# A change to a kernel

A Trainium2 kernel in raw Bass. Each change is traced through the code before it is run; then its result is given, and at the end why.

## The inputs

From the reference program:

~~~python
kernel_name = 'mk_xattn_ffn_d2_seqx_r4_843b65'
~~~

The reference program's inputs, by name, type and shape:

~~~text
x: float32 [2, 512, 256]
ctx_1024: float32 [2, 1024, 256]
fside_Bx16xSxS2_0: float32 [2, 16, 512, 1024]
fside_SxS2_0: float32 [512, 1024]
mask_1x1xSxS2_bk1: bool [1, 1, 512, 1024]
mask_BxS2_bf0: bool [2, 1024]
L0_xattn_Wq: float32 [256, 256]
L0_xattn_bq: float32 [256]
L0_xattn_Wk: float32 [256, 256]
L0_xattn_bk: float32 [256]
L0_xattn_Wv: float32 [256, 256]
L0_xattn_bv: float32 [256]
L0_xattn_Wo: float32 [256, 256]
L0_xattn_bo: float32 [256]
L0_ffn_router_w: float32 [256, 8]
L0_ffn_w0_kernel: float32 [8, 256, 1368]
L0_ffn_w1_kernel: float32 [8, 256, 1368]
L0_ffn_wo_kernel: float32 [8, 1368, 256]
L1_xattn_Wq: float32 [256, 256]
L1_xattn_bq: float32 [256]
L1_xattn_Wk: float32 [256, 256]
L1_xattn_bk: float32 [256]
L1_xattn_Wv: float32 [256, 256]
L1_xattn_bv: float32 [256]
L1_xattn_Wo: float32 [256, 256]
L1_xattn_bo: float32 [256]
L1_ffn_conf_w: float32 [8, 256]
L1_ffn_conf_b: float32 [8]
L1_ffn_gate_w: float32 [8, 1024, 256]
L1_ffn_up_w: float32 [8, 1024, 256]
L1_ffn_down_w: float32 [8, 256, 1024]
L1_ffn_wealth: float32 [8]
~~~

## The kernel

This version passes the check below. Parts that the changes do not touch are left out, as marked.

~~~python
from contextlib import ExitStack, contextmanager
import concourse.bass as bass
# ... lines 3 to 9 stand in the diff
ALU = mybir.AluOpType
ACT = mybir.ActivationFunctionType
AX = mybir.AxisListType
P = 128
B, SQ, SK, D = 2, 512, 1024, 256
NH, DH = 16, 16
TOK = B * SQ
NT = TOK // P
DT = D // P
QT = SQ // P
KT = SK // P
HG = 4
NG = NH // HG
# ... lines 23 to 25 left out
BIG = float(2.0 ** 100)
# ... lines 27 to 29 left out
STACK = 6 * DH
PADROW = STACK
# ... lines 32 to 35 left out
class Prog:
    def __init__(self, nc, t):
        self.nc, self.t, self.sems = nc, t, []
    def sem(self, name):
        s = self.nc.alloc_semaphore(name=name)
        self.sems.append(s)
        return s
# ... lines 43 to 51 left out
    def sb(self, ctx, name, shape, dt):
        return ctx.enter_context(self.nc.sbuf_tensor(name, shape, dt))
    def banks(self, ctx, name, n):
        return ctx.enter_context(self.nc.psum_tensor(name, [P, n, 512], F32))
def setup(pr, m):
    nc, t = pr.nc, pr.t
    with pr.stage() as c:
        ctxT = pr.sb(c, "ctxT", [P, DT, B * SK], F32)
# ... lines 60 to 65 left out
        parts = pr.sb(c, "k_parts", [P, 3, DT, B * SK], BF16)
        vals1 = pr.sb(c, "vals1", [P, B * KT, D], F32)
        mrow = pr.sb(c, "mask_rows", [P, QT, SK // 4], U32)
        mcol = pr.sb(c, "mask_cols", [P, KT, SQ // 4], U32)
# ... lines 70 to 72 left out
        x_in, init = pr.sem("x_in"), pr.sem("stack_init")
        w_in = [pr.sem(f"wkv_in{l}") for l in range(2)]
        ctx_in = [pr.sem(f"ctx_in{i}") for i in range(4)]
        id_zero, id_done, const_done = pr.sem("id_zero"), pr.sem("id_done"), pr.sem("const_done")
        k_ready, k_full, k_hi = pr.sem("k_ready"), pr.sem("k_full_done"), pr.sem("k_hi_done")
        k_rest, k_mid, k_lo = pr.sem("k_rest_done"), pr.sem("k_mid_done"), pr.sem("k_lo_done")
        v_ready, v_done, v_out, m_in, s_mask = (pr.sem(x) for x in ("v_ready", "v_done", "v_out", "m_in", "s_mask"))
        k_out = [pr.sem(f"k_out{u}") for u in range(2 * DT)]
        CH = B * SK // 512
        NK = DT * CH
        NV = B * KT
# ... lines 84 to 86 left out
        with nc.Block() as block:
            @block.sync
            def _(sp):
                for l in range(2):
                    sp.dma_start(wk[:, l], t[f"wkT{l}"].rearrange("(t p) n -> p t n", p=P)).then_inc(w_in[l], 16)
                    sp.dma_start(bk[:, l], t[f"bk{l}"]).then_inc(w_in[l], 16)
                    if l == 0:
                        for i in range(4):
                            cols = slice(i * 512, (i + 1) * 512)
                            sp.dma_start(ctxT[:, :, cols],
                                         t["ctxT"][:, cols].rearrange("(t p) n -> p t n", p=P)).then_inc(ctx_in[i], 16)
                    sp.dma_start(wv[:, l], t[f"wvT{l}"].rearrange("(t p) n -> p t n", p=P)).then_inc(w_in[l], 16)
                    sp.dma_start(bv[:, l], t[f"bv{l}"].partition_broadcast(P)).then_inc(w_in[l], 16)
                    if l == 0:
                        sp.dma_start(mrow[:], t["mask"].rearrange("(t p) k -> p t k", p=P)).then_inc(m_in, 16)
                        sp.dma_start(mcol[:], t["maskT"].rearrange("(t p) k -> p t k", p=P)).then_inc(m_in, 16)
                sp.dma_start(pr.x[:], t["x"].rearrange("(t p) d -> p t d", p=P)).then_inc(x_in, 16)
                for l in range(2):
                    for dt in range(DT):
# ... lines 106 to 109 left out
                        for part in range(3):
                            sp.dma_start(t["k_scr"][l, part, dt * P:(dt + 1) * P, :],
                                         parts[:, part, dt]).then_inc(k_out[u], 16)
# ... lines 113 to 119 left out
            def _(pool):
                nc.gpsimd.memset(pr.ident[:], 0.0).then_inc(id_zero, 1)
                nc.gpsimd.memset(pr.lower[:], 1.0).then_inc(id_zero, 1)
                nc.gpsimd.memset(pr.ones[:], 1.0).then_inc(id_zero, 1)
                pool.wait_ge(id_zero, 3)
                nc.gpsimd.affine_select(out=pr.ident[:], in_=pr.ident[:], compare_op=ALU.not_equal, fill=1.0,
                                        base=0, pattern=[[-1, P]], channel_multiplier=1).then_inc(id_done, 1)
                nc.gpsimd.affine_select(out=pr.lower[:], in_=pr.lower[:], compare_op=ALU.is_gt, fill=0.0,
# ... lines 128 to 134 stand in the diff
                               allow_small_or_imprecise_dtypes=True).then_inc(const_done, 1)
                nc.gpsimd.memset(pr.V[0][:], 1.0).then_inc(const_done, 1)
                nc.gpsimd.memset(pr.V[1][:], 1.0).then_inc(const_done, 1)
                pool.wait_ge(const_done, 4)
                stack_ones(pr, pool, init)
                pool.wait_ge(m_in, 32)
                nc.gpsimd.tensor_scalar(m.bias_hi[:], mcol[:].bitcast(U8), -BIG, None, ALU.mult).then_inc(s_mask, 1)
# ... lines 142 to 148 stand in the diff
                    pe.wait_ge(w_in[l], 64)
                    for r in range(NK):
                        n = l * NK + r
                        _, dt, ch = tile_of(n)
# ... lines 153 to 169 left out
            def _(act):
                def middle(n):
                    l, dt, ch = tile_of(n)
                    act.wait_ge(k_rest, n + 1)
                    nc.scalar.activation(parts[:, 1, dt, ch * 512:(ch + 1) * 512], rest[:, n % 2],
                                         ACT.Copy).then_inc(k_mid, 1)
# ... lines 176 to 193 left out
            def _(dve):
                def low(n):
                    l, dt, ch = tile_of(n)
                    dve.wait_ge(k_mid, n + 1)
                    nc.vector.tensor_tensor(parts[:, 2, dt, ch * 512:(ch + 1) * 512], rest[:, n % 2],
                                            parts[:, 1, dt, ch * 512:(ch + 1) * 512],
                                            ALU.subtract).then_inc(k_lo, 1)
                for l in range(2):
                    for r in range(NK):
# ... lines 203 to 208 left out
                        nc.vector.tensor_tensor(rest[:, n % 2], full[:, n % 2],
                                                parts[:, 0, dt, ch * 512:(ch + 1) * 512],
                                                ALU.subtract).then_inc(k_rest, 1)
# ... lines 212 to 215 left out
                    for r in range(NV):
                        n = l * NV + r
                        dve.wait_ge(v_ready, n + 1)
                        nc.vector.tensor_tensor(vals[l][:, r], vps[:, n % 4, 0:D], bv[:, l],
                                                ALU.add).then_inc(v_done, 1)
class NormSteps:
    def __init__(self, pr, c, tag):
        self.pr, self.tag = pr, tag
# ... lines 224 to 231 left out
    def vector(self, dve):
        nc, pr = self.pr.nc, self.pr
# ... lines 234 to 245 left out
        nc.vector.tensor_scalar(self.root[:], self.root[:], -0.5, 1.5, ALU.mult, ALU.add).then_inc(self.s_rstd, 1)
# ... lines 247 to 249 left out
        for i in range(NT):
            nc.vector.tensor_scalar(pr.y[:, i], pr.x[:, i], self.mv[:, i, 0:1], self.rstd[:, i:i + 1],
                                    ALU.subtract, ALU.mult).then_inc(self.s_y, 1)
    def pool(self, pool):
        pool.wait_ge(self.s_mv, NT)
        self.pr.nc.gpsimd.tensor_scalar(self.var[:], self.mv[:, :, 1], EPS, None, ALU.add).then_inc(self.s_var, 1)
    def tensor(self, pe, ps):
        for j in range(NT // 2):
# ... lines 258 to 260 left out
            for i in range(2):
                for k in range(DT):
                    mm = pe.transpose(ps[:, j % 2, (k * 2 + i) * P:(k * 2 + i + 1) * P],
                                      self.pr.y[:, 2 * j + i, k * P:(k + 1) * P], self.pr.ident[:])
            mm.then_inc(self.s_tr, 1)
    def scalar(self, act, ps):
        act.wait_ge(self.s_var, 1)
        self.pr.nc.scalar.activation(self.root[:], self.var[:], ACT.Sqrt).then_inc(self.s_root, 1)
        for j in range(NT // 2):
            act.wait_ge(self.s_tr, j + 1)
            self.pr.nc.scalar.activation(self.pr.yT[:, :, 2 * j * P:2 * (j + 1) * P],
                                         ps[:, j % 2].rearrange("p (k n) -> p k n", k=DT),
                                         ACT.Copy).then_inc(self.s_yT, 1)
def k_stack(pr, sp, l, m, i, b):
    for r in range(6):
        sp.dma_start(pr.K[b][r * DH:(r + 1) * DH, bass.ds(i % 2, 1)].rearrange("d o h k -> d (o h) k"),
                     pr.t["k_scr"][l, K_PARTS[r], bass.ds(i * (HG * DH), HG * DH), b * SK:(b + 1) * SK]
                     .rearrange("(h d) k -> d h k", h=HG)).then_inc(m.load[b], 16)
def q_stack(pr, sp, l, m, i, b):
    for r in range(6):
        sp.dma_start(pr.Q[b][r * DH:(r + 1) * DH, bass.ds(i % 2, 1)].rearrange("d o h k -> d (o h) k"),
                     pr.t["q_scr"][l, Q_PARTS[r], bass.ds(i * (HG * DH), HG * DH), b * SQ:(b + 1) * SQ]
                     .rearrange("(h d) k -> d h k", h=HG)).then_inc(m.load[b], 16)
def stack_ones(pr, pool, done):
    n = 0
    for X, rows, value in ((pr.K, slice(STACK, ROWS), 1.0), (pr.Q, slice(STACK, ROWS), 1.0),
                           (pr.K, slice(PADROW, PADROW + 1), 0.0)):
        for b in range(B):
# ... lines 289 to 291 left out
def prepare_attention(pr, c, l, m):
    nc, t = pr.nc, pr.t
    with pr.stage() as c:
# ... lines 295 to 302 left out
        qps = pr.banks(c, f"q_ps{l}", 4)
        if l == 1:
            padin = pr.sb(c, "pad_in", [1, B * SK // 4], U32)
            padbf = pr.sb(c, "pad_bf", [1, B, SK], BF16)
# ... lines 307 to 314 stand in the diff
            @block.sync
            def _(sp):
# ... lines 317 to 329 stand in the diff
                    sp.wait_ge(q_hi, CH * (dt + 1))
                    sp.wait_ge(q_mid, CH * (dt + 1))
                    sp.wait_ge(q_lo, CH * (dt + 1))
                    for part in range(3):
                        sp.dma_start(t["q_scr"][l, part, dt * P:(dt + 1) * P, :], parts[:, part, dt]).then_inc(q_out, 16)
                sp.wait_ge(q_out, 16 * 3 * DT)
# ... lines 336 to 358 stand in the diff
                pe.wait_ge(w_in, 32)
                pe.wait_ge(norm.s_yT, NT // 2)
                for n in range(NQ):
                    dt, ch = divmod(n, CH)
# ... lines 363 to 367 left out
            def _(act):
                def middle(n):
                    dt, ch = divmod(n, CH)
                    act.wait_ge(q_rest, n + 1)
                    nc.scalar.activation(parts[:, 1, dt, ch * 512:(ch + 1) * 512], rest[:, n % 2],
                                         ACT.Copy).then_inc(q_mid, 1)
                norm.scalar(act, tps)
                act.wait_ge(w_in, 32)
                nc.scalar.activation(bq4[:], bq[:], ACT.Copy, scale=0.25).then_inc(b4, 1)
                act.wait_ge(b4, 1)
                for n in range(NQ):
# ... lines 379 to 382 left out
                    nc.scalar.activation(full[:, n % 2], qps[:, n % 4], ACT.Identity, bias=bq4[:, dt:dt + 1],
                                         scale=0.25).then_inc(q_full, 1)
                    nc.scalar.activation(parts[:, 0, dt, ch * 512:(ch + 1) * 512], qps[:, n % 4], ACT.Identity,
                                         bias=bq4[:, dt:dt + 1], scale=0.25).then_inc(q_hi, 1)
# ... lines 387 to 395 stand in the diff
                    dt, ch = divmod(n, CH)
                    dve.wait_ge(q_mid, n + 1)
                    nc.vector.tensor_tensor(parts[:, 2, dt, ch * 512:(ch + 1) * 512], rest[:, n % 2],
                                            parts[:, 1, dt, ch * 512:(ch + 1) * 512], ALU.subtract).then_inc(q_lo, 1)
                norm.vector(dve)
                for n in range(NQ):
# ... lines 402 to 404 left out
                    if n >= 2:
                        dve.wait_ge(q_lo, n - 1)
                    nc.vector.tensor_tensor(rest[:, n % 2], full[:, n % 2],
                                            parts[:, 0, dt, ch * 512:(ch + 1) * 512], ALU.subtract).then_inc(q_rest, 1)
# ... lines 409 to 419 stand in the diff
    nc, t = pr.nc, pr.t
    with pr.stage() as c:
        K, Q, V, load = pr.K, pr.Q, pr.V, m.load
        prob = pr.sb(c, f"prob{l}", [P, 2, HG, SQ], F32)
        junk = pr.sb(c, f"junk{l}", [P, 2, 512], F32)
        mx = pr.sb(c, f"mx{l}", [P, 2, HG, QT, 2], F32)
# ... lines 426 to 428 left out
        s_ps = pr.banks(c, f"s_ps{l}", 2)
        st_ps = pr.banks(c, f"st_ps{l}", 4)
        o_ps = pr.banks(c, f"o_ps{l}", 1)
        m_ps = c.enter_context(nc.psum_tensor(f"m_ps{l}", [P, 1024], BF16))
# ... lines 433 to 445 stand in the diff
                    unit(i, b, True)
            for b in range(B):
                unit(NG - 1, b, b == 0)
        def nxt(i, b):
            return i * 2 + b + 1, 1 - b
        def a_jobs(kt):
            first = sum(A_SPLIT[:kt])
            return range(first, first + A_SPLIT[kt])
        def passed(eng, step):
            eng.sem_inc(step, 1)
        with nc.Block() as block:
            @block.sync
            def _(sp):
                def stacks(i, b):
                    sp.wait_ge(load[b], i * (16 * N_DMA))
                    passed(sp, sp_step)
                    k_stack(pr, sp, l, m, i, b)
# ... lines 463 to 473 stand in the diff
                def values(u, i, b):
                    pool.wait_ge(evac_done, u + 1)
                    passed(pool, pool_step)
                    nc.gpsimd.tensor_copy(V[b][:, :, :, 0:DH],
                                          m.vals[:, b * KT:(b + 1) * KT, bass.ds(i * (HG * DH), HG * DH)]
                                          .rearrange("p k (h d) -> p k h d", h=HG)).then_inc(v_copied, 1)
                def half(u, b, c2):
                    hs = slice(2 * c2, 2 * c2 + 2)
# ... lines 482 to 484 left out
                    passed(pool, pool_step)
                    nc.gpsimd.tensor_scalar(mneg[:, c2].rearrange("p (h q) -> p h q", h=2), mx[:, b, hs, :, 1], -BIG / 2, -1.0, ALU.max, ALU.mult).then_inc(chain, 1)
                    pool.wait_ge(chain, n + 1)
                    passed(pool, pool_step)
                    nc.gpsimd.tensor_copy(mpart[:, c2, :, 1], mneg[:, c2]).then_inc(chain, 1)
                    pool.wait_ge(chain, n + 2)
                    passed(pool, pool_step)
                    nc.gpsimd.tensor_tensor(mrest[:, c2], mneg[:, c2], mpart[:, c2, :, 1], ALU.subtract).then_inc(chain, 1)
                    pool.wait_ge(chain, n + 3)
                    passed(pool, pool_step)
                    nc.gpsimd.tensor_copy(mpart[:, c2, :, 2], mrest[:, c2]).then_inc(chain, 1)
                    pool.wait_ge(chain, n + 4)
# ... lines 497 to 502 stand in the diff
                nc.gpsimd.tensor_tensor(pr.x[:], pr.x[:], m.bo[:].unsqueeze(1).broadcast_to([P, NT, D]),
                                        ALU.add).then_inc(x_bias, 1)
                half(0, 0, 0)
                half(0, 0, 1)
                def unit(i, b, has_next):
                    if has_next:
                        u, nb = nxt(i, b)
# ... lines 510 to 515 stand in the diff
            def _(pe):
                pe.sem_inc(pv_done, 2)
                def stack(X, rows, k, h, cols):
                    return X[0:rows, bass.ds(k, 1), h, cols].rearrange("r o c -> r (o c)")
                def row_scores(u, i, b, jobs):
                    for j in jobs:
                        h, half, qt = j // 8, j % 8 // 4, j % 4
                        pe.wait_ge(mx_done, u * 32 + j + 1)
                        pe.matmul(s_ps[:, j % 2], stack(Q[b], MROW, i % 2, h, slice(qt * P, (qt + 1) * P)),
                                  stack(K[b], MROW, i % 2, h, slice(half * 512, (half + 1) * 512)), start=True, stop=True).then_inc(s_ready, 1)
                def turn_max(u, b, c2):
                    pe.wait_ge(mp_done, u * 2 + c2 + 1)
                    pe.wait_ge(mrow_done, u * 2 + c2 + 2)
                    for k in range(2 * QT):
                        mm = pe.transpose(m_ps[STACK:ROWS, k * P:(k + 1) * P], mpart[:, c2, k], pr.ident_bf[:])
                    mm.then_inc(mt_done, 1)
                def col_scores(u, i, b, kt, hp):
                    n = u * 16 + kt * 2 + hp
                    slot = hp
                    pe.wait_ge(exp_done, n + 1)
                    for e in range(2):
# ... lines 537 to 548 stand in the diff
                    if kt == 0:
                        pe.wait_ge(evac_done, u + 2)
                        pe.wait_ge(v_copied, u + 1)
                    for h in range(HG):
                        mm = pe.matmul(o_ps[32 * h:32 * h + 32, 0], V[b][:, kt, h], prob[:, kt % 2, h],
                                       start=(kt == 0), stop=(kt == KT - 1))
                    mm.then_inc(pv_done, 1)
# ... lines 556 to 559 left out
                def unit(i, b, has_next):
                    u = i * 2 + b
                    un, nb = nxt(i, b)
                    for kt in range(KT):
                        jobs = list(a_jobs(kt)) if has_next else []
                        if kt == 0 and has_next:
                            pe.wait_ge(load[nb], (i + b) * (16 * N_DMA) + 16 * N_DMA)
                        if kt == 0:
                            pe.wait_ge(mrow_done, u * 2 + 3)
                        col_scores(u, i, b, kt, 0)
                        row_scores(un, i + b, nb, jobs[:2])
                        if kt == 0:
                            pe.wait_ge(mrow_done, u * 2 + 4)
                        col_scores(u, i, b, kt, 1)
                        row_scores(un, i + b, nb, jobs[2:4])
                        if kt >= 1:
                            weigh(u, b, kt - 1)
                        row_scores(un, i + b, nb, jobs[4:])
                        if kt == TURN_AT and has_next:
                            turn_max(un, nb, 0)
                    if has_next:
                        turn_max(un, nb, 1)
                    weigh(u, b, KT - 1)
                units(pe, unit)
            @block.scalar
            def _(act):
                nc.scalar.activation(prob[:, 0, 0, 0:8], pr.ones[:, 0:8], ACT.Copy).then_inc(exp_done, 2)
                nc.scalar.activation(prob[:, 0, 0, 8:16], pr.ones[:, 0:8], ACT.Copy).then_inc(evac_done, 2)
                nc.scalar.activation(prob[:, 0, 0, 16:24], pr.ones[:, 0:8], ACT.Copy).then_inc(mrow_done, 2)
                def max_row(u, i, b, c2):
                    act.wait_ge(mt_done, u * 2 + c2 + 1)
                    nc.scalar.activation(Q[b][STACK:ROWS, bass.ds(i % 2, 1), 2 * c2:2 * c2 + 2].rearrange("p o h q -> p (o h q)"),
                                         m_ps[STACK:ROWS, :], ACT.Copy).then_inc(mrow_done, 1)
                max_row(0, 0, 0, 0)
                max_row(0, 0, 0, 1)
                def unit(i, b, has_next):
                    u = i * 2 + b
                    un, nb = nxt(i, b)
                    for kt in range(KT):
# ... lines 599 to 608 stand in the diff
                            max_row(un, i + b, nb, 0)
                    if has_next:
                        max_row(un, i + b, nb, 1)
                    act.wait_ge(pv_done, u * 8 + KT + 2)
                    nc.scalar.activation(m.out[:, bass.ds(i, 1), b], o_ps[:, 0], ACT.Copy).then_inc(evac_done, 1)
                units(act, unit)
            @block.vector
            def _(dve):
                nc.vector.memset(mx[:], 0.0).then_inc(mx_done, 2)
                def row_max(u, b, jobs):
                    for j in jobs:
                        h, half, qt = j // 8, j % 8 // 4, j % 4
                        dve.wait_ge(s_ready, u * 32 + j + 1)
                        rows = m.bias_rows
                        first = -4 * BIG
                        if half:
                            dve.wait_ge(mx_done, u * 32 + j + 1 - 4 + 2)
                            first = mx[:, b, h, qt, 0:1]
                        passed(dve, dve_step)
                        nc.vector.tensor_tensor_reduce(out=junk[:, j % 2], in0=s_ps[:, j % 2],
                                                       in1=rows[:, qt, half * 512:(half + 1) * 512],
                                                       scale=1.0, scalar=first, op0=ALU.add, op1=ALU.max,
                                                       accum_out=mx[:, b, h, qt, half:half + 1]).then_inc(mx_done, 1)
                row_max(0, 0, range(32))
                def unit(i, b, has_next):
# ... lines 634 to 647 stand in the diff
    with pr.stage() as c:
        sums = pr.sb(c, f"sums{l}", [P, 2, NH], F32)
        rec = pr.sb(c, f"rec{l}", [P, 2, NH], F32)
        o = pr.sb(c, f"o_tok{l}", [P, 2, D], F32)
# ... lines 652 to 657 left out
        with nc.Block() as block:
            @block.tensor
            def _(pe):
                def to_tokens(i):
# ... lines 662 to 664 left out
                    for g in range(NG):
                        mm = pe.transpose(o_ps[:, i % 3, g * P:(g + 1) * P], m.out[:, g, b, q * P:(q + 1) * P], pr.ident[:])
                    mm.then_inc(o_ready, 1)
                def back(i):
# ... lines 669 to 671 left out
                    for k in range(DT):
                        mm = pe.transpose(t_ps[:, i % 2, k * P:(k + 1) * P], o[:, i % 2, k * P:(k + 1) * P], pr.ident[:])
# ... lines 674 to 692 left out
            def _(act):
                for i in range(NT):
# ... lines 695 to 697 left out
                    nc.scalar.activation(oT[:, i % 2], t_ps[:, i % 2, 0:D].rearrange("p (k n) -> p k n", k=DT),
                                         ACT.Copy).then_inc(t_done, 1)
            @block.vector
            def _(dve):
                def add(i):
                    dve.wait_ge(y_ready, i + 1)
                    nc.vector.tensor_tensor(pr.x[:, i], pr.x[:, i], y_ps[:, i % 2, 0:D], ALU.add).then_inc(x_done, 1)
                for i in range(NT):
# ... lines 706 to 714 left out
                    nc.vector.tensor_tensor(o[:, i % 2].rearrange("p (h d) -> p h d", h=NH), heads[:, :, 0:DH],
                                            rec[:, i % 2].unsqueeze(2).broadcast_to([P, NH, DH]),
                                            ALU.mult).then_inc(o_done, 1)
                    if i >= 2:
                        add(i - 2)
                add(NT - 2)
                add(NT - 1)
                dve.wait_ge(x_done, NT)
def attention_memory(pr, c, l):
# ... lines 724 to 733 stand in the diff
    return m
def attention_layer(pr, l):
    with pr.stage() as c:
        m = attention_memory(pr, c, l)
# ... lines 738 to 740 left out
        m.out = pr.sb(c, f"o_all{l}", [P, NG, B, SQ], F32)
        attend(pr, l, m)
        project(pr, l, m)
def moe_capacity(pr):
# ... lines 745 to 747 left out
    with pr.stage() as c:
# ... lines 749 to 760 left out
        with pr.stage() as c1:
# ... lines 762 to 779 left out
            with nc.Block() as block:
# ... lines 781 to 789 left out
                def _(pe):
# ... lines 791 to 814 left out
                    for j in range(NT // 2):
                        if j >= 2:
                            pe.wait_ge(ct_done, j - 1)
                        for i in range(2):
                            for h in range(2):
                                mm = pe.transpose(tps[:, j % 2, (h * 2 + i) * P:(h * 2 + i + 1) * P],
                                                  comb[:, 2 * j + i, 4 * h:4 * h + 4].rearrange("p e c -> p (e c)"),
                                                  pr.ident[:])
                        mm.then_inc(ct_ready, 1)
                @block.scalar
                def _(act):
# ... lines 826 to 828 left out
                    for g in range(NT):
                        act.wait_ge(d_ready, g + 1)
                        nc.scalar.activation(ein[:, :, :, g * CAP:(g + 1) * CAP],
                                             dps[:, g % 2].rearrange("p (k e c) -> p k e c", k=DT, e=E0),
                                             ACT.Copy).then_inc(d_done, 1)
                    act.wait_ge(d_done, NT)
                @block.vector
                def _(dve):
# ... lines 837 to 842 left out
                    over_e = lambda a: a.unsqueeze(2).broadcast_to([P, NT, E0])
                    order = pr.desc[:].unsqueeze(1).broadcast_to([P, NT, E0])
# ... lines 845 to 850 left out
                    def keep(k, one_hot, counted):
# ... lines 852 to 856 left out
                        link(v.tensor_reduce(where[:], tmp[:], AX.X, ALU.add))
                        link(v.tensor_tensor(amount[k][:], one_hot[:], over_e(gate[k][:]), ALU.mult))
                        link(v.tensor_tensor(spot[k][:], pr.place[:].unsqueeze(1).broadcast_to([P, NT, CAP]),
                                             where[:].unsqueeze(2).broadcast_to([P, NT, CAP]), ALU.is_equal))
# ... lines 861 to 864 left out
                    v.tensor_tensor(raw[:], logits, over_e(top[:]), ALU.subtract).then_inc(x_sub, 1)
                    dve.wait_ge(x_exp, 1)
                    link(v.tensor_reduce(low[:], raw[:], AX.X, ALU.add))
# ... lines 868 to 871 left out
                    v.tensor_scalar(only[:], first[:], -1.0, 1.0, ALU.mult, ALU.add).then_inc(m1_done, 1)
# ... lines 873 to 880 left out
                    for k, dst in enumerate((comb, disp)):
                        for g in range(NT):
                            ins = v.tensor_tensor(dst[:, g], amount[k][:, g].unsqueeze(2).broadcast_to([P, E0, CAP]),
                                                  spot[k][:, g].unsqueeze(1).broadcast_to([P, E0, CAP]), ALU.mult)
                    link(ins)
                    v.tensor_tensor(comb[:], comb[:], disp[:], ALU.add).then_inc(disp_done, 1)
# ... lines 887 to 902 left out
        with nc.Block() as block:
# ... lines 904 to 961 left out
            def _(dve):
# ... lines 963 to 973 left out
                for g in range(NT):
                    dve.wait_ge(y_ready, g + 1)
                    nc.vector.tensor_tensor(pr.x[:, g], pr.x[:, g], y_ps[:, g % 2, 0:D], ALU.add).then_inc(y_done, 1)
                dve.wait_ge(y_done, NT)
def moe_top2(pr):
    nc, t = pr.nc, pr.t
    with pr.stage() as c:
# ... lines 981 to 992 left out
        with pr.stage() as c1:
# ... lines 994 to 1006 left out
            steps = pr.sb(c1, "steps", [P, 8], F32)
# ... lines 1008 to 1019 left out
            b_step, c_done, r_ready, diff_done, exp_done, hot_done, i_ready = (
                pr.sem(x) for x in ("b_step", "c_done", "r_ready", "diff_done", "bexp_done", "hot_done", "i_ready"))
            with nc.Block() as block:
# ... lines 1023 to 1033 left out
                def _(pool):
                    g = nc.gpsimd
                    loose = dict(allow_small_or_imprecise_dtypes=True)
                    g.iota(steps[:], pattern=[[P, 8]], base=0, channel_multiplier=0, **loose).then_inc(iota_done, 1)
# ... lines 1038 to 1060 left out
                def _(act):
# ... lines 1062 to 1065 left out
                    nc.scalar.activation(low[:], low[:], ACT.Exp).then_inc(exp_done, 1)
                @block.vector
                def _(dve):
# ... lines 1069 to 1084 left out
                    v.tensor_tensor(bids[:], rps[:, 0, 0:NT * E1].rearrange("p (g e) -> p g e", g=NT), by_e(cb[:]),
                                    ALU.add).then_inc(z_done, 1)
# ... lines 1087 to 1094 left out
                    v.tensor_tensor(chosen[:], one[0][:], one[1][:], ALU.add).then_inc(c_done, 1)
                    v.tensor_tensor(low[:], top[1][:], top[0][:], ALU.subtract).then_inc(diff_done, 1)
                    dve.wait_ge(exp_done, 1)
# ... lines 1098 to 1109 left out
                    link(v.tensor_reduce(tiles[:], grid, AX.X, ALU.add))
                    link(v.tensor_copy(end[:, 0:1], tiles[:, 0:1]))
                    for e in range(1, E1):
                        link(v.tensor_tensor(end[:, e:e + 1], end[:, e - 1:e], tiles[:, e:e + 1], ALU.add))
                    link(v.tensor_tensor(start[:], end[:], tiles[:], ALU.subtract))
                    link(v.tensor_tensor(big[:, :, 0:7], end[:, 0:7].unsqueeze(1).broadcast_to([P, TILES, 7]),
                                         line[:, 0:TILES].unsqueeze(2).broadcast_to([P, TILES, 7]), ALU.is_le))
                    link(v.tensor_reduce(expert[:], big[:, :, 0:7], AX.X, ALU.add))
                    link(v.tensor_tensor(big[:, :, 0:4], expert[:].unsqueeze(2).broadcast_to([P, TILES, 4]),
                                         line[:, 1:8:2].unsqueeze(1).broadcast_to([P, TILES, 4]), ALU.is_equal))
                    link(v.tensor_reduce(odd[:], big[:, :, 0:4], AX.X, ALU.add))
                    link(v.tensor_copy(table[:, 0:TILES], odd[:]))
                    link(v.tensor_scalar(table[:, TILES:2 * TILES], expert[:], 1.0, None, ALU.add))
                    link(v.tensor_scalar(table[:, 2 * TILES:], end[:], 1.0, None, ALU.add))
                    for k in range(2):
                        link(v.tensor_tensor(tmp[:], one[k][:], rank[:], ALU.mult))
                        link(v.tensor_reduce(place[:], tmp[:], AX.X, ALU.add))
                        link(v.tensor_tensor(tmp[:, :, 0:7], place[:].unsqueeze(2).broadcast_to([P, NT, 7]),
                                             steps[:, 1:8].unsqueeze(1).broadcast_to([P, NT, 7]), ALU.is_ge))
                        link(v.tensor_reduce(full[:], tmp[:, :, 0:7], AX.X, ALU.add))
                        link(v.tensor_tensor(tmp[:], one[k][:], by_e(start[:]), ALU.mult))
                        link(v.tensor_reduce(tile_no[:], tmp[:], AX.X, ALU.add))
                        link(v.scalar_tensor_tensor(out=slot_f[:], in0=tile_no[:], scalar=float(P), in1=place[:],
                                                    op0=ALU.mult, op1=ALU.add))
                        link(v.tensor_copy(slots[:, k], slot_f[:]))
                        link(v.tensor_tensor(tile_no[:], tile_no[:], full[:], ALU.add))
                        link(v.scalar_tensor_tensor(out=place_k[k][:], in0=full[:], scalar=-float(P), in1=place[:],
                                                    op0=ALU.mult, op1=ALU.add))
                        link(v.tensor_tensor(hot_row[:, k * NT:(k + 1) * NT],
                                             place_k[k][:].unsqueeze(2).broadcast_to([P, NT, P]),
                                             line[:].unsqueeze(1).broadcast_to([P, NT, P]), ALU.is_equal))
                        mine = hot_tile[:, k * NT:(k + 1) * NT]
                        link(v.tensor_tensor(mine, tile_no[:].unsqueeze(2).broadcast_to([P, NT, TILES]),
                                             line[:, 0:TILES].unsqueeze(1).broadcast_to([P, NT, TILES]), ALU.is_equal))
                        ins = v.tensor_tensor(mine, mine, token[:].unsqueeze(2).broadcast_to([P, NT, TILES]), ALU.mult)
# ... lines 1145 to 1162 left out
        ready, pool_step, now_done, xt_ready, xT_done = (
            pr.sem(x) for x in ("weights_ready", "pool_step", "now_done", "xt_ready", "xT_done"))
# ... lines 1165 to 1174 left out
        with nc.Block() as block:
            @block.sync
            def _(sp):
# ... lines 1178 to 1181 left out
                with sp.Fori(1, E1 // 2) as i:
                    for s in range(2):
                        last = sp.value_load(table[0:1, bass.ds(i * 2 + s - 2 + 2 * TILES, 1)], min_val=1, max_val=TILES + 1)
# ... lines 1185 to 1189 left out
            def _(pool):
                def fetch(T, s):
                    pool.wait_ge(xt_ready, T + 1)
                    pool.sem_inc(pool_step, 1)
                    nc.gpsimd.tensor_copy(now[:, s:s + 1], rows[:, bass.ds(T, 1)]).then_inc(now_done, 1)
                    pool.wait_ge(now_done, T + 1)
                    pool.sem_inc(pool_step, 1)
                    pool.indirect_dma_start(out=xg[:, s], out_offset=None, in_=t["y_scr"],
                                            in_offset=bass.IndirectOffsetOnAxis(ap=now[:, s:s + 1], axis=0),
                                            bounds_check=TOK - 1).then_inc(xg_in[s], 16)
                tiles_of(pool, lambda T, i, s, has_next: fetch(T, s))
                pool.wait_ge(y_sent, 16 * TILES)
                for g in range(NT):
                    for k in range(2):
                        pool.indirect_dma_start(out=back[:, g, k], out_offset=None, in_=t["row_scr"],
                                                in_offset=bass.IndirectOffsetOnAxis(ap=slots[:, k, g:g + 1], axis=0),
                                                bounds_check=TILES * P - 1).then_inc(back_in[g], 16)
            @block.tensor
            def _(pe):
                pe.sem_inc(xt_ready, 2)
                pe.sem_inc(y_ready, 1)
                def turn_x(T, i, s):
                    pe.wait_ge(xg_in[s], i * 16 + 16)
                    for k in range(DT):
                        mm = pe.transpose(xt_ps[:, 0, k * P:(k + 1) * P], xg[:, s, k * P:(k + 1) * P], pr.ident[:])
                    mm.then_inc(xt_ready, 1)
                def up(w, slot, bank, h, done):
                    for k in range(DT):
                        mm = pe.matmul(gu_ps[:, bank], xgT[:, k], w[:, bass.ds(slot, 1), k, h * 512:(h + 1) * 512],
                                       start=(k == 0), stop=(k == DT - 1))
                    mm.then_inc(done, 1)
                def turn_prod(T, h):
                    pe.wait_ge(prod_done, T * 2 + h + 3)
                    for j in range(4):
                        mm = pe.transpose(tr_ps[:, h, j * P:(j + 1) * P], prod[:, h, j * P:(j + 1) * P], pr.ident[:])
                    mm.then_inc(tr_ready, 1)
                def down(T, slot, h):
# ... lines 1227 to 1229 left out
                    for j in range(4 * h, 4 * h + 4):
                        mm = pe.matmul(y_ps[:, 0, 0:D], prodT[:, j], wd[:, bass.ds(slot, 1), j],
# ... lines 1232 to 1234 left out
                def tile(T, i, s, has_next):
                    slot = pe.value_load(table[0:1, bass.ds(T, 1)], min_val=0, max_val=1)
                    need = pe.value_load(table[0:1, bass.ds(T + TILES, 1)], min_val=1, max_val=E1)
# ... lines 1238 to 1240 left out
                    up(wg, slot, 0, 0, g_ready)
                    up(wu, slot, 1, 0, u_ready)
                    pe.wait_ge(prod_done, T * 2 + 2)
                    up(wg, slot, 2, 1, g_ready)
                    turn_prod(T, 0)
                    up(wu, slot, 3, 1, u_ready)
                    down(T, slot, 0)
                    turn_prod(T, 1)
                    if has_next:
                        turn_x(T + 1, i + s, 1 - s)
                    down(T, slot, 1)
# ... lines 1252 to 1254 left out
            def _(act):
                def tile(T, i, s, has_next):
# ... lines 1257 to 1260 left out
                    nc.scalar.activation(prodT[:, 4:8], tr_ps[:, 1].rearrange("p (j n) -> p j n", j=4),
                                         ACT.Copy).then_inc(pT_done[1], 1)
                    act.wait_ge(y_ready, T + 2)
                    nc.scalar.activation(y_all[:, bass.ds(T, 1)], y_ps[:, 0, 0:D], ACT.Copy).then_inc(y_copied, 1)
                    act.wait_ge(y_copied, T + 2)
                    act.dma_start(t["row_scr"][bass.ds(T * P, P)], y_all[:, bass.ds(T, 1)]
# ... lines 1267 to 1270 left out
            def _(dve):
# ... lines 1272 to 1278 left out
                def tile(T, i, s, has_next):
# ... lines 1280 to 1283 left out
                    if has_next:
# ... lines 1285 to 1288 left out
                for g in range(NT):
                    dve.wait_ge(back_in[g], 32)
                    for k in range(2):
                        nc.vector.scalar_tensor_tensor(out=pr.x[:, g], in0=back[:, g, k], scalar=share[k][:, g:g + 1],
                                                       in1=pr.x[:, g], op0=ALU.mult, op1=ALU.add).then_inc(x_done, 1)
                        dve.wait_ge(x_done, 2 * g + k + 1)
def main_program(nc, t, stages=99):
    with ExitStack() as ctx:
        pr = Prog(nc, t)
        pr.x = pr.sb(ctx, "x_tok", [P, NT, D], F32)
        pr.y = pr.sb(ctx, "y_tok", [P, NT, D], F32)
# ... lines 1300 to 1306 stand in the diff
        pr.lower = pr.sb(ctx, "lower", [P, P], F32)
        pr.ones = pr.sb(ctx, "ones", [P, P], F32)
        pr.desc = pr.sb(ctx, "desc", [P, 8], F32)
        pr.place = pr.sb(ctx, "place", [P, CAP], F32)
# ... lines 1311 to 1323 left out
def laid_out(v):
    import numpy as np
    a = {k: np.asarray(x) for k, x in v.items()}
    T = lambda x: np.ascontiguousarray(np.swapaxes(x, -1, -2))
    flag = lambda x: np.ascontiguousarray(x).view(np.uint32)
    t = {
        "x": a["x"].reshape(TOK, D),
        "ctxT": T(a["ctx_1024"].reshape(B * SK, D)),
        "mask": flag(a["mask_1x1xSxS2_bk1"].reshape(SQ, SK)),
        "maskT": flag(T(a["mask_1x1xSxS2_bk1"].reshape(SQ, SK))),
        "amask": a["fside_SxS2_0"],
        "amaskT": T(a["fside_SxS2_0"]),
# ... lines 1336 to 1346 left out
            t[f"b{n}{l}"] = T(a[f"L{l}_xattn_b{n}"].reshape(DT, P))
        for n in "vo":
            t[f"b{n}{l}"] = a[f"L{l}_xattn_b{n}"]
    return {k: np.ascontiguousarray(x) for k, x in t.items()}
# ... lines 1351 to 1356 stand in the diff
    "e_scr": ([E0, NT * CAP, D], F32),
}
def kernel(**inputs):
    import concourse.bacc as bacc
# ... lines 1361 to 1370 left out
    return r.results[0]["out"].reshape(B, SQ, D)
~~~

## The check

Each version is built for the chip and then run in the instruction-level simulator with its race detector on. The run must end, and the outputs must be finite and agree with the reference within bounds. A version can fail by a data race, a semaphore race, a deadlock, NaN or inf, wrong values, a read of memory that it has not written, or a refusal by the build. The simulator fills memory that was never written with NaN and refuses most reads of bytes that still belong to an earlier tile. The race detector takes semaphore waits and drains, with what follows from them, as order. Queue order serves between TensorE's matmuls and transposes, except in the row-tile case below; on another engine it does not order a compute instruction's write after an earlier compute instruction's read, whatever the distance. It also counts as data races, when nothing orders them, two engines on one PSUM bank and 32-partition quadrant, reads included; two matmuls from different row tiles of one tiling mode into one bank and quadrant; and two Pool instructions in which different Q7 cores both read or both write the same 16 partitions, the cores being counted from each operand's start partition. A wait on an engine's compute instruction covers its earlier compute instructions. Most reads of SBUF or PSUM bytes last written under another tensor's name are refused, padding included.

## Change 1, to the kernel above

~~~diff
--- before.py
+++ after.py
@@ -3,7 +3,6 @@
 from concourse import mybir
 F32 = mybir.dt.float32
 BF16 = mybir.dt.bfloat16
-F32R = mybir.dt.float32r
 U8 = mybir.dt.uint8
 U32 = mybir.dt.uint32
 I32 = mybir.dt.int32
@@ -128,7 +127,10 @@
                                         base=0, pattern=[[1, P]], channel_multiplier=-1).then_inc(id_done, 1)
                 pool.wait_ge(id_done, 2)
                 nc.gpsimd.tensor_copy(pr.ident_bf[:], pr.ident[:]).then_inc(id_done, 1)
-                nc.gpsimd.tensor_copy(pr.ident_r[:], pr.ident[:]).then_inc(id_done, 1)
+                for p in range(3):
+                    blk = slice(32 * p, 32 * p + 32)
+                    pool.wait_ge(id_done, 3 + p)
+                    nc.gpsimd.tensor_copy(pr.ident3[blk], pr.ident[blk, blk]).then_inc(id_done, 1)
                 nc.gpsimd.iota(pr.desc[:], pattern=[[-1, 8]], base=8, channel_multiplier=0,
                                allow_small_or_imprecise_dtypes=True).then_inc(const_done, 1)
                 nc.gpsimd.iota(pr.place[:], pattern=[[1, CAP]], base=0, channel_multiplier=0,
@@ -142,7 +144,7 @@
                 nc.gpsimd.tensor_scalar(m.bias_rows[:], mrow[:].bitcast(U8), -BIG, None, ALU.mult).then_inc(s_mask, 1)
                 pool.wait_ge(s_mask, 2)
                 pool.wait_ge(const_done, 4)
-                pool.wait_ge(id_done, 4)
+                pool.wait_ge(id_done, 6)
             @block.tensor
             def _(pe):
                 for l in range(2):
@@ -307,8 +309,7 @@
         w_in, m_in, v_in = pr.sem(f"wq_in{l}"), pr.sem(f"m_in{l}"), pr.sem(f"v_in{l}")
         b4, q_ready, q_full, q_hi = (pr.sem(f"{x}{l}") for x in ("bq4_", "q_ready", "q_full_", "q_hi"))
         q_rest, q_mid, q_lo, q_out = (pr.sem(f"{x}{l}") for x in ("q_rest_", "q_mid", "q_lo", "q_out"))
-        s_pad, pad_out, s_mask, rows_in = (pr.sem(f"{x}{l}") for x in ("s_pad", "pad_out", "s_mask", "rows_in"))
-        b_hi, b_lo = pr.sem(f"b_hi{l}"), pr.sem(f"b_lo{l}")
+        s_pad, pad_out, rows_in = (pr.sem(f"{x}{l}") for x in ("s_pad", "pad_out", "rows_in"))
         CH = TOK // 512
         NQ = DT * CH
         with nc.Block() as block:
@@ -317,13 +318,19 @@
                 sp.dma_start(wq[:], t[f"wqT{l}"].rearrange("(t p) n -> p t n", p=P)).then_inc(w_in, 16)
                 sp.dma_start(bq[:], t[f"bq{l}"]).then_inc(w_in, 16)
                 if l == 1:
-                    sp.dma_start(m.bias_cols[:], t["amaskT"].rearrange("(t p) k -> p t k", p=P)).then_inc(m_in, 16)
                     sp.dma_start(padin[:], t["pad"].rearrange("b k -> (b k)").unsqueeze(0)).then_inc(m_in, 16)
                 k_stack(pr, sp, l, m, 0, 0)
                 k_stack(pr, sp, l, m, 0, 1)
                 if l == 1:
+                    sp.wait_ge(s_pad, 1)
+                    for b in range(B):
+                        sp.dma_start(pr.K[b][PADROW:PADROW + 1].rearrange("p s h k -> p (s h) k"),
+                                     padbf[:, b].unsqueeze(1).broadcast_to([1, 2 * HG, SK])).then_inc(pad_out, 16)
                     sp.dma_start(m.vals[:], t["v_scr"]).then_inc(v_in, 16)
                     sp.dma_start(m.bias_rows[:], t["amask"].rearrange("(t p) k -> p t k", p=P)).then_inc(rows_in, 16)
+                    for part in range(3):
+                        sp.dma_start(m.bias3[32 * part:32 * part + 32], t["mask_scr"][part]
+                                     .rearrange("(j r) k q -> r j (k q)", r=32)).then_inc(rows_in, 16)
                 sp.dma_start(m.wo[:], t[f"woT{l}"].rearrange("(t p) n -> p t n", p=P)).then_inc(m.wo_in, 16)
                 sp.dma_start(m.bo[:], t[f"bo{l}"].partition_broadcast(P)).then_inc(m.wo_in, 16)
                 for dt in range(DT):
@@ -336,23 +343,17 @@
                 q_stack(pr, sp, l, m, 0, 0)
                 q_stack(pr, sp, l, m, 0, 1)
                 if l == 1:
-                    sp.wait_ge(s_pad, 1)
-                    for b in range(B):
-                        for s in range(2):
-                            for h in range(HG):
-                                sp.dma_start(pr.K[b][PADROW:PADROW + 1, s, h], padbf[:, b]).then_inc(pad_out, 16)
-                    sp.wait_ge(pad_out, 16 * B * 2 * HG)
+                    sp.wait_ge(pad_out, 16 * B)
                     sp.wait_ge(v_in, 16)
-                    sp.wait_ge(rows_in, 16)
+                    sp.wait_ge(rows_in, 64)
             @block.gpsimd
             def _(pool):
                 norm.pool(pool)
                 if l == 1:
-                    pool.wait_ge(m_in, 32)
-                    nc.gpsimd.tensor_scalar(m.bias_cols[:], m.bias_cols[:], -BIG, None, ALU.max).then_inc(s_mask, 1)
+                    pool.wait_ge(m_in, 16)
                     nc.gpsimd.tensor_scalar(padbf[:].rearrange("p b k -> p (b k)"), padin[:].bitcast(U8), -BIG, None,
                                             ALU.mult).then_inc(s_pad, 1)
-                    pool.wait_ge(s_mask, 1)
+                    pool.wait_ge(s_pad, 1)
             @block.tensor
             def _(pe):
                 norm.tensor(pe, tps)
@@ -387,9 +388,6 @@
                     if n >= 1:
                         middle(n - 1)
                 middle(NQ - 1)
-                if l == 1:
-                    act.wait_ge(s_mask, 1)
-                    nc.scalar.activation(m.bias_hi[:], m.bias_cols[:], ACT.Copy).then_inc(b_hi, 1)
             @block.vector
             def _(dve):
                 def low(n):
@@ -409,11 +407,6 @@
                     if n >= 1:
                         low(n - 1)
                 low(NQ - 1)
-                if l == 1:
-                    dve.wait_ge(b_hi, 1)
-                    nc.vector.tensor_tensor(m.bias_lo[:], m.bias_cols[:], m.bias_hi[:].bitcast(F32),
-                                            ALU.subtract).then_inc(b_lo, 1)
-                    dve.wait_ge(b_lo, 1)
 class Mem:
     pass
 def attend(pr, l, m):
@@ -433,13 +426,14 @@
         init, x_bias = pr.sem(f"mpart_init{l}"), pr.sem(f"x_bias{l}")
         s_ready, mx_done = pr.sem(f"s_ready{l}"), pr.sem(f"mx_done{l}")
         chain, mp_done, mt_done, mrow_done = (pr.sem(f"{x}{l}") for x in ("chain", "mp_done", "mt_done", "mrow_done"))
-        st_ready, add_done, exp_done, pv_done = (pr.sem(f"{x}{l}") for x in ("st_ready", "add_done", "exp_done", "pv_done"))
+        st_ready, exp_done, pv_done = (pr.sem(f"{x}{l}") for x in ("st_ready", "exp_done", "pv_done"))
         pool_step, dve_step, sp_step = (pr.sem(f"{x}_step{l}") for x in ("pool", "dve", "sp"))
         evac_done, v_copied = (pr.sem(f"{x}{l}") for x in ("evac_done", "v_copied"))
+        if l == 0:
+            cols = pr.sb(c, "mask1_cols", [P, KT, SQ], F32)
+            cparts = pr.sb(c, "mask1_parts", [P, 3, KT, SQ], BF16)
+            cols_in, cut_step, cut_done, cut_out = (pr.sem(x) for x in ("cols_in", "cut_step", "cut_done", "cut_out"))
         N_DMA = 12
-        def on_pe(kt, hp):
-            return True
-        n_added = [sum(not on_pe(k, 1) for k in range(kt + 1)) for kt in range(KT)]
         def units(eng, unit):
             with eng.Fori(0, NG - 1) as i:
                 for b in range(B):
@@ -463,11 +457,18 @@
                     q_stack(pr, sp, l, m, i, b)
                 for b in range(B):
                     stacks(1, b)
+                if l == 0:
+                    sp.dma_start(cols[:], t["amaskT"].rearrange("(t p) k -> p t k", p=P)).then_inc(cols_in, 16)
                 with sp.Fori(2, NG) as i:
                     for b in range(B):
                         sp.wait_ge(st_ready, (i * 2 + b - 3) * 16)
                         passed(sp, sp_step)
                         stacks(i, b)
+                if l == 0:
+                    sp.wait_ge(cut_done, KT)
+                    for part in range(3):
+                        sp.dma_start(t["mask_scr"][part], cparts[:, part]).then_inc(cut_out, 16)
+                    sp.wait_ge(cut_out, 48)
             @block.gpsimd
             def _(pool):
                 nc.gpsimd.memset(mpart[:], 1.0).then_inc(init, 1)
@@ -497,6 +498,19 @@
                     passed(pool, pool_step)
                     nc.gpsimd.tensor_tensor(mpart[:, c2, :, 3], mrest[:, c2], mpart[:, c2, :, 2],
                                             ALU.subtract).then_inc(mp_done, 1)
+                def cut_mask(kt):
+                    x = cols[:, bass.ds(kt, 1)].rearrange("p o q -> p (o q)")
+                    part = [cparts[:, k, bass.ds(kt, 1)].rearrange("p o q -> p (o q)") for k in range(3)]
+                    steps = [lambda: nc.gpsimd.tensor_scalar(x, x, -BIG, None, ALU.max),
+                             lambda: nc.gpsimd.tensor_copy(part[0], x),
+                             lambda: nc.gpsimd.tensor_tensor(x, x, part[0], ALU.subtract),
+                             lambda: nc.gpsimd.tensor_copy(part[1], x),
+                             lambda: nc.gpsimd.tensor_tensor(part[2], x, part[1], ALU.subtract)]
+                    for k, step in enumerate(steps):
+                        if k:
+                            pool.wait_ge(cut_step, kt * 4 + k)
+                            passed(pool, pool_step)
+                        step().then_inc(cut_step if k < 4 else cut_done, 1)
                 values(0, 0, 0)
                 pool.wait_ge(init, 1)
                 pool.wait_ge(m.wo_in, 32)
@@ -510,6 +524,10 @@
                         values(u, i + b, nb)
                         half(u, nb, 0)
                         half(u, nb, 1)
+                    if l == 0:
+                        cut_mask(i * 2 + b)
+                if l == 0:
+                    pool.wait_ge(cols_in, 16)
                 units(pool, unit)
                 pool.wait_ge(x_bias, 1)
             @block.tensor
@@ -537,12 +555,13 @@
                         h = 2 * hp + e
                         mm = pe.matmul(st_ps[:, 2 * slot + e], stack(K[b], ROWS, i % 2, h, slice(kt * P, (kt + 1) * P)),
                                        stack(Q[b], ROWS, i % 2, h, slice(0, SQ)),
-                                       start=True, stop=not on_pe(kt, hp))
-                        if on_pe(kt, hp):
-                            layers = [m.bias_hi] if l == 0 else [m.bias_hi, m.bias_lo]
-                            for x in layers:
-                                mm = pe.matmul(st_ps[:, 2 * slot + e], (pr.ident_r if l else pr.ident_bf)[:], x[:, kt], start=False,
-                                               stop=(x is layers[-1]))
+                                       start=True, stop=False)
+                        if l == 0:
+                            mm = pe.matmul(st_ps[:, 2 * slot + e], pr.ident_bf[:], m.bias_hi[:, kt], start=False, stop=True)
+                        else:
+                            for j in range(4):
+                                mm = pe.matmul(st_ps[32 * j:32 * j + 32, 2 * slot + e], pr.ident3[:],
+                                               m.bias3[:, j, kt], start=False, stop=True)
                     mm.then_inc(st_ready, 1)
                 def weigh(u, b, kt):
                     pe.wait_ge(exp_done, u * 16 + 2 * kt + 4)
@@ -599,10 +618,7 @@
                         for hp in range(2):
                             if hp == 0:
                                 act.wait_ge(pv_done, u * 8 + kt + 1)
-                            if on_pe(kt, hp):
-                                act.wait_ge(st_ready, u * 16 + kt * 2 + hp + 1)
-                            else:
-                                act.wait_ge(add_done, u * n_added[-1] + n_added[kt])
+                            act.wait_ge(st_ready, u * 16 + kt * 2 + hp + 1)
                             nc.scalar.activation(prob[:, kt % 2, 2 * hp:2 * hp + 2], st_ps[:, 2 * hp:2 * hp + 2],
                                                  ACT.Exp).then_inc(exp_done, 1)
                         if kt == TURN_AT and has_next:
@@ -634,14 +650,8 @@
                     u = i * 2 + b
                     un, nb = nxt(i, b)
                     for kt in range(KT):
-                        jobs = list(a_jobs(kt)) if has_next else []
-                        row_max(un, nb, jobs[:2])
-                        if not on_pe(kt, 1):
-                            dve.wait_ge(st_ready, u * 16 + kt * 2 + 2)
-                            nc.vector.tensor_tensor(st_ps[:, 2:4], st_ps[:, 2:4],
-                                                    m.bias_cols[:, kt].unsqueeze(1).broadcast_to([P, 2, SQ]),
-                                                    ALU.add).then_inc(add_done, 1)
-                        row_max(un, nb, jobs[2:])
+                        if has_next:
+                            row_max(un, nb, a_jobs(kt))
                 units(dve, unit)
 def project(pr, l, m):
     nc = pr.nc
@@ -724,10 +734,10 @@
     m = Mem()
     m.vals = pr.sb(c, f"vals_all{l}", [P, B * KT, D], F32)
     m.bias_rows = pr.sb(c, f"bias_rows{l}", [P, QT, SK], F32)
-    m.bias_hi = pr.sb(c, f"bias_hi{l}", [P, KT, SQ], F32R if l else BF16)
-    if l == 1:
-        m.bias_lo = pr.sb(c, "bias_lo", [P, KT, SQ], F32R)
-        m.bias_cols = pr.sb(c, "bias_cols", [P, KT, SQ], F32)
+    if l == 0:
+        m.bias_hi = pr.sb(c, "bias_hi", [P, KT, SQ], BF16)
+    else:
+        m.bias3 = pr.sb(c, "bias3", [3 * 32, 4, KT, SQ], BF16)
     m.wo = pr.sb(c, f"wo{l}", [P, DT, D], F32)
     m.bo = pr.sb(c, f"bo{l}", [P, D], F32)
     m.load, m.wo_in = [pr.sem(f"kq_in{l}{b}") for b in range(B)], pr.sem(f"wo_in{l}")
@@ -1300,7 +1310,7 @@
         pr.yT = pr.sb(ctx, "y_T", [P, DT, TOK], F32)
         pr.ident = pr.sb(ctx, "ident", [P, P], F32)
         pr.ident_bf = pr.sb(ctx, "ident_bf", [P, P], BF16)
-        pr.ident_r = pr.sb(ctx, "ident_r", [P, P], F32R)
+        pr.ident3 = pr.sb(ctx, "ident3", [3 * 32, 32], BF16)
         pr.K = [pr.sb(ctx, f"k_stack{b}", [P, 2, HG, SK], BF16) for b in range(B)]
         pr.Q = [pr.sb(ctx, f"q_stack{b}", [P, 2, HG, SQ], BF16) for b in range(B)]
         pr.V = [pr.sb(ctx, f"v_unit{b}", [P, KT, HG, 32], F32) for b in range(B)]
@@ -1351,6 +1361,7 @@
 SCRATCH = {
     "k_scr": ([2, 3, D, B * SK], BF16),
     "q_scr": ([2, 3, D, TOK], BF16),
+    "mask_scr": ([3, P, KT, SQ], BF16),
     "v_scr": ([P, B * KT, D], F32),
     "y_scr": ([TOK, D], F32),
     "row_scr": ([TILES * P, D], F32),
~~~

### Trace

1. Hunks in order.
- `F32R` removed.
- setup, Pool: `ident_r` copy replaced by three copies `ident[blk, blk]` → `ident3[blk]`; final wait `id_done` 4 → 6.
- prepare_attention: semaphores `s_mask`, `b_hi`, `b_lo` dropped.
- SP, l=1: `bias_cols` load dropped; two broadcast pad DMAs moved behind `k_stack`; three DMAs `mask_scr` → `bias3` on `rows_in`.
- SP tail: `pad_out` 32, `rows_in` 64.
- Pool: `m_in` 16, final wait on `s_pad`.
- ACT and DVE hi/lo blocks removed.
- attend: `add_done` dropped; l=0 gains `cols` (F32), `cparts` (BF16), four semaphores.
- SP: load of `cols`; store `cparts` → `mask_scr` after `cut_done`.
- Pool: `cut_mask` once per unit, after `cols_in`.
- PE `col_scores`: l=1 adds the mask by four matmuls into `st_ps[32*j:32*j+32]`.
- ACT, DVE: dead `on_pe` branches removed.
- Memory: `bias3`, `ident3`, `mask_scr`.

2. `ident3`. The two `affine_select` bring `id_done` to 2, the `ident_bf` copy to 3. p=0 waits 3 and makes 4, p=1 waits 4 and makes 5, p=2 waits 5 and makes 6. The final wait of 6 matches, and each copy is ordered behind the one before. Partition 32p+r holds row r of a 32×32 identity, all 96×32 elements written.

Pool neighbours: do unordered Pool instructions conflict over cores? Cores count from each operand's start partition, so the p=2 copy has core 0 reading and writing partitions 64–79, and core 1 partitions 80–95. The next lines carry no wait on it:
`nc.gpsimd.iota(pr.desc[:], ...)`, `nc.gpsimd.iota(pr.place[:], ...)`, `nc.gpsimd.memset(pr.V[0][:], 1.0)`.
These start at partition 0, so core 4 writes partitions 64–79 and core 5 writes 80–95. The copy's write to `ident3[64:96]` by cores 0 and 1 and the iota's write to `desc` by cores 4 and 5 fall on the same 16-partition groups. The check counts two Pool instructions in which different Q7 cores both write the same 16 partitions as a data race; the rule as stated names partitions, not bytes. The Trainium skill, "GPSIMD Engine Reference", states that consecutive Pool instructions are no barrier between cores. The only wait covering p=2 is `pool.wait_ge(id_done, 6)` at the end of the block. `pool.wait_ge(const_done, 4)` comes after the iotas and memsets. The removed `ident_r` copy started at partition 0, where core numbering agreed with the iotas, so this pairing is new. The author guarded p=0→1→2 and `ident_bf`→p=0, but left the iota after p=2 unguarded. Finding: unordered pair, different cores, partitions 64–95.

Earlier side: p=1 (partitions 32–63, cores 0–1) is preceded by wait 4, which covers all earlier Pool work, and followed by wait 5. That one closes.

3. Pad row. `m_in` now has one DMA, 16 matches. SP waits `s_pad` ≥ 1 before the pad DMAs. Pool runs `norm.pool` first, which waits `s_mv` from DVE; DVE's norm does not depend on later SP DMAs in the printed lines, so no cycle. The destination is `K[b][96:97]` as [1, 8, 1024], the source repeats `padbf` eight times; a repeated source is allowed. `k_stack` writes rows 0–95, disjoint from row 96. Two DMAs give 32 = `16 * B`. Closed by that count.

4. `bias3`. `mask_scr[part]` is [128, 8, 512]; `"(j r) k q -> r j (k q)"` gives [32, 4, 4096], written to `bias3[32*part:32*part+32]`, shape [32, 4, 8, 512], the same element count. So `bias3[32*part + r, j, kt, q]` is part `part` of key 32j+r in tile kt. `rows_in` takes 16 + 3·16 = 64, and the single wait is at 64. `mask_scr` is written in attend of layer 0 and `cut_out` reaches 48 before that block ends.

5. Mask matmuls, l=1. lhsT `ident3` [96, 32], rhs `bias3[:, j, kt]` [96, 512], output 32 partitions from 32j. out[r, q] sums the three parts of key 32j+r, which is the partition 32j+r of the score tile. The score matmul has `start=True` over 128 partitions and sets the written bits of all four quadrants; the four later ones add with `start=False`. All four start at row 0, so they are column tiles in different quadrants, with no row-tile conflict. The `st_ready` increment sits on j=3, and matmuls complete in program order. A column tile at partition 96 already occurs in `weigh`, and the rule is a start of 0/32/64/96. Arithmetic holds.

6. `cut_mask`. Units run kt = i·2+b = 0…5 in the loop, then 6 and 7. kt=0: step 0 makes `cut_step` 1, steps 1–4 wait 1, 2, 3, 4, and step 4 increments `cut_done`. kt=1 waits 5…8; kt=7 waits 29…32. Four increments per kt match `kt*4+k`. Step 0 of kt+1 has no wait but touches another slice of `cols`, and all operands start at partition 0. `cut_done` reaches 8 = KT. Does SP block the load? `cols` is issued after `stacks(1, b)`, which wait only on `load[b]` ≥ 192 from the earlier stage. Pool waits `cols_in` after its prologue. No cycle. Values: after the max with −2^100, hi = bf16(x), and −2^100 is exact, so the rests are 0; three bf16 parts carry an fp32 value. Pool operands are SBUF only.

7. Removed waits. `add_done` was never used with `on_pe` true. DVE `row_max(un, nb, a_jobs(kt))` runs the same jobs in the same order. The removed `b_lo` wait was DVE's last; SP still waits `q_lo`.

8. Space per partition. l=0 attend grows by `cols` 16 KiB and `cparts` 24 KiB; `ident_r` frees 512 B. Printed l=0 total: x, y, yT 24; K 32; Q 16; V 8; vals 16; bias_rows 16; bias_hi 8; wo+bo 3; out 16; prob 16; junk 4; new 40: about 199 KiB plus roughly 2 KiB of constants. The passing l=1 held 48 KiB of bias tensors where l=0 now holds 8 + 40 = 48, so the peak equals one already built. l=1 falls to 32 KiB. It fits.

9. Weighing. Counts, values, shapes and space close. The open item is step 2: the third `ident3` copy, starting at partition 64, is followed without a wait by full-width Pool writes, in setup, on every schedule. If the detector applies that rule only to overlapping bytes, the version passes. As the rule is worded, the forecast is a data race, met first in setup.

Verdict before the run: it fails with a data race (chance of passing: 40 in 100).

### Result

The version failed with a data race.

~~~text
RaceCondition: Serialization hazard (Pool instruction with Q7 core 0 writing SBUF partitions 64-79 then Pool instruction with Q7 core 4 writing SBUF partitions 64-79): the earlier instruction is Pool instruction #14 and engine Pool is only synchronized with Pool instructions through #13 when the current instruction issues; two Q7 cores both reading, or both writing, the same 16 SBUF partitions at the same time can corrupt data and hang the Pool engine (seen on trn2 hardware). Make the Pool engine wait for the earlier instruction's completion before it issues the current one.
Earlier instruction:
I-116 :  PL TensorCopy wait:S[id_done]>=5 out=[dt.bfloat16@ident3_set+2048:[[32, 32], [1, 32]]] in=[dt.float32@ident_set+8256:[[128, 32], [1, 32]]]  update:S[id_done]++1
Current instruction:
I-117 :  PL Iota out=[dt.float32@desc_set:[[8, 128], [1, 8]]] pattern=[[-1, 8]] base=8 channel_multiplier=0  update:S[const_done]++1
~~~

## Trying a fix

Step 2 found this fault: instruction #14 is its p=2 copy into `ident3`, waiting `id_done` >= 5, with core 0 on partitions 64-79. The `desc` iota writes them with core 4, while Pool is synchronized only through #13. A wait for 6 before that iota also covers the later full-width writes.

~~~diff
--- before.py
+++ after.py
@@ -132,4 +132,5 @@
                     pool.wait_ge(id_done, 3 + p)
                     nc.gpsimd.tensor_copy(pr.ident3[blk], pr.ident[blk, blk]).then_inc(id_done, 1)
+                pool.wait_ge(id_done, 6)
                 nc.gpsimd.iota(pr.desc[:], pattern=[[-1, 8]], base=8, channel_multiplier=0,
                                allow_small_or_imprecise_dtypes=True).then_inc(const_done, 1)
~~~

The two `affine_select`, the `ident_bf` copy and three `ident3` copies bring `id_done` to exactly 6, so the wait can be met and puts the p=2 copy before every later Pool instruction. Nothing it waits for depends on another engine's later work, and no space is added. The remaining risk is a fault hidden behind this early one, in the quadrant-wise mask matmuls, `cut_mask` in the loop or the broadcast pad DMAs; their counts and orders close on paper. Chance of passing: 86 in 100.

The patched version passed the check.

The run confirms that waiting for `id_done` 6 before the first iota removes the race. The mask matmuls, `cut_mask` and the pad DMAs passed with it, though no run tested them apart. The patched version was not run on a chip. The patch cures the fault. It gives up only the overlap of the p=2 copy with the following iotas and memsets.

## Why change 1 failed

The deciding rule comes from the check and the message: two unordered Pool instructions in which different Q7 cores both read, or both write, the same 16 partitions conflict, even where the tensors share no bytes. Here both write.

The same iota stood in the passing kernel without a wait. There the preceding `ident_r` copy started at partition 0, so the core numbers agreed.

The message reports corruption and hangs seen on trn2 hardware.

The trace in hindsight. Step 2 decided it, and its finding holds. One sentence of it is false: the wait for `id_done` 6 at the block's end is not the only one covering p=2. A wait on an engine's compute instruction covers its earlier compute instructions, so `pool.wait_ge(const_done, 4)` covers it too; that wait also stands after the iotas, too late to help.

The result settles the doubt in step 9: the rule applies by partitions, with no bytes shared. The trace named no second fault, and the patched version ran to the end without one. That run agrees with steps 3 to 8 but tests none of them alone.

Step 3 rested on the partly left-out `norm.vector` for "no cycle". Step 6 rested on the left-out end of the stage for the `load[b]` state. Step 8 rested on left-out allocations and a guessed "roughly 2 KiB of constants".

To carry over. When a change adds or moves a Pool instruction whose operand starts at another partition than its Pool neighbours' operands, number the cores from each start. Where different cores would both read, or both write, the same 16 partitions, a completion wait or an explicit drain must stand between the two instructions, even where they touch different tensors. A wait chain inside a loop whose wait stands before the trip's instruction covers each trip's predecessor but not the last trip.
